# Rescheduling of the next image's group-norm statistics within the per-image pipeline, with neighbouring reorderings on the tensor, scalar, vector and Pool engines

A Trainium2 kernel in raw Bass, reviewed for correctness before it was run.

## The reference

~~~python
import numpy as np
import jax
import jax.numpy as jnp
def _softmax(x, axis=-1):
    return jax.nn.softmax(x, axis=axis)
def _gelu(x):
    return jax.nn.gelu(x, approximate=True)
def _silu(x):
    return jax.nn.silu(x)
def _sigmoid(x):
    return jax.nn.sigmoid(x)
def _layernorm(x, axis=-1, eps=1e-05):
    m = jnp.mean(x, axis=axis, keepdims=True)
    v = jnp.var(x, axis=axis, keepdims=True)
    return (x - m) / jnp.sqrt(v + eps)
def _scatter_add(tgt, idx, src, axis=0):
    return tgt.at[idx].add(src)
def _segment_sum(src, seg, n):
    return jax.ops.segment_sum(src, seg, n)
kernel_name = 'mk_conv_attn_hybrid_d2_conv_nchw512_r2_f0da52'
def setup_inputs(seed: int=0):
    np.random.seed(seed)
    _w = jnp.asarray
    def _rec_inputs():
        import jax
        import jax.numpy as jnp
        _gk = jax.random.key(seed)
        x = 7.22e-05 + 1 * jax.random.normal(jax.random.fold_in(_gk, 1), (16, 256, 32, 32), jnp.float32)
        return x
    x = _rec_inputs()
    def _L0_conv_setup():
        import jax, jax.numpy as jnp
        import numpy as np
        GROUPS = 8
        EPS = 1e-05
        def group_norm(x, w, b, groups=GROUPS, eps=EPS):
            B, C, H, W = x.shape
            xg = x.reshape(B, groups, C // groups, H, W)
            mean = xg.mean(axis=(2, 3, 4), keepdims=True)
            var = xg.var(axis=(2, 3, 4), keepdims=True)
            xg = (xg - mean) * jax.lax.rsqrt(var + eps)
            x = xg.reshape(B, C, H, W)
            return x * w[None, :, None, None] + b[None, :, None, None]
        key = jax.random.key(seed)
        ks = jax.random.split(key, 7)
        C = 256
        x = jax.random.normal(ks[0], (16, C, 32, 32), dtype=jnp.float32)
        norm_w = jnp.ones((C,), dtype=jnp.float32)
        norm_b = jnp.zeros((C,), dtype=jnp.float32)
        s = 1.0 / np.sqrt(C)
        qkv_w = jax.random.uniform(ks[1], (3 * C, C), jnp.float32, -s, s)
        qkv_b = jax.random.uniform(ks[2], (3 * C,), jnp.float32, -s, s)
        proj_w = jax.random.uniform(ks[3], (C, C), jnp.float32, -s, s)
        proj_b = jax.random.uniform(ks[4], (C,), jnp.float32, -s, s)
        return {'x': x, 'norm_w': norm_w, 'norm_b': norm_b, 'qkv_w': qkv_w, 'qkv_b': qkv_b, 'proj_w': proj_w, 'proj_b': proj_b}
    _L0_conv_all = _L0_conv_setup()
    _L0_conv_in = {k: v for k, v in _L0_conv_all.items() if k in ('norm_w', 'norm_b', 'qkv_w', 'qkv_b', 'proj_w', 'proj_b')}
    del _L0_conv_all
    def _L1_attn_setup():
        import jax, jax.numpy as jnp
        import numpy as np
        EPS = 1e-12
        key = jax.random.key(seed)
        x = jax.random.normal(key, (8, 1024, 256), dtype=jnp.float32)
        return {'x': x}
    _L1_attn_all = _L1_attn_setup()
    _L1_attn_in = {k: v for k, v in _L1_attn_all.items() if k in ()}
    del _L1_attn_all
    def _L1_ffn_setup():
        import jax, jax.numpy as jnp
        import numpy as np
        IN_FEATURES = 256
        FEATURES = 256
        BATCH, SEQ = (8, 4096)
        def _ste(x_orig, y_proc):
            return x_orig + jax.lax.stop_gradient(y_proc - x_orig)
        key = jax.random.key(seed)
        kx, kw = jax.random.split(key)
        x = jax.random.normal(kx, (BATCH, SEQ, IN_FEATURES), dtype=jnp.float32)
        weight = jax.random.normal(kw, (IN_FEATURES, FEATURES), dtype=jnp.float32) / np.sqrt(IN_FEATURES)
        bias = jnp.zeros((FEATURES,), dtype=jnp.float32)
        return {'x': x, 'weight': weight, 'bias': bias}
    _L1_ffn_all = _L1_ffn_setup()
    _L1_ffn_in = {k: v for k, v in _L1_ffn_all.items() if k in ('weight', 'bias')}
    del _L1_ffn_all
    return {'x': x, 'L0_conv_norm_w': _L0_conv_in['norm_w'], 'L0_conv_norm_b': _L0_conv_in['norm_b'], 'L0_conv_qkv_w': _L0_conv_in['qkv_w'], 'L0_conv_qkv_b': _L0_conv_in['qkv_b'], 'L0_conv_proj_w': _L0_conv_in['proj_w'], 'L0_conv_proj_b': _L0_conv_in['proj_b'], 'L1_ffn_weight': _L1_ffn_in['weight'], 'L1_ffn_bias': _L1_ffn_in['bias']}
def reference(x, L0_conv_norm_w, L0_conv_norm_b, L0_conv_qkv_w, L0_conv_qkv_b, L0_conv_proj_w, L0_conv_proj_b, L1_ffn_weight, L1_ffn_bias):
    import jax
    import jax.numpy as jnp
    def _L0_conv_ref(x, norm_w, norm_b, qkv_w, qkv_b, proj_w, proj_b):
        import jax, jax.numpy as jnp
        import numpy as np
        GROUPS = 8
        EPS = 1e-05
        def group_norm(x, w, b, groups=GROUPS, eps=EPS):
            B, C, H, W = x.shape
            xg = x.reshape(B, groups, C // groups, H, W)
            mean = xg.mean(axis=(2, 3, 4), keepdims=True)
            var = xg.var(axis=(2, 3, 4), keepdims=True)
            xg = (xg - mean) * jax.lax.rsqrt(var + eps)
            x = xg.reshape(B, C, H, W)
            return x * w[None, :, None, None] + b[None, :, None, None]
        B, C, H, W = x.shape
        h_in = x
        xn = group_norm(x, norm_w, norm_b)
        qkv = jnp.einsum('oc,bchw->bohw', qkv_w, xn) + qkv_b[None, :, None, None]
        q, k, v = jnp.split(qkv, 3, axis=1)
        q = q.reshape(B, C, H * W)
        k = k.reshape(B, C, H * W)
        v = v.reshape(B, C, H * W)
        attn = jnp.einsum('bci,bcj->bij', q, k) / jnp.sqrt(jnp.asarray(C, x.dtype))
        attn = jax.nn.softmax(attn, axis=-1)
        out = jnp.einsum('bij,bcj->bci', attn, v).reshape(B, C, H, W)
        out = jnp.einsum('oc,bchw->bohw', proj_w, out) + proj_b[None, :, None, None]
        return h_in + out
    def _L1_attn_ref(x):
        import jax, jax.numpy as jnp
        import numpy as np
        EPS = 1e-12
        xn = x / (jnp.linalg.norm(x, axis=-1, keepdims=True) + EPS)
        scores = jnp.einsum('bid,bjd->bij', xn, xn)
        scores = scores * scores
        weights = jax.nn.softmax(scores, axis=-1)
        context = jnp.einsum('bij,bjd->bid', weights, x)
        return context
    def _L1_ffn_ref(x, weight, bias):
        import jax, jax.numpy as jnp
        import numpy as np
        IN_FEATURES = 256
        FEATURES = 256
        BATCH, SEQ = (8, 4096)
        def _ste(x_orig, y_proc):
            return x_orig + jax.lax.stop_gradient(y_proc - x_orig)
        weight_centered = weight - jnp.mean(weight)
        weight_bin = jnp.sign(weight_centered)
        weight_bin_ste = _ste(weight, weight_bin)
        scale_gamma = jnp.mean(jnp.abs(weight))
        effective_weight = weight_bin_ste * scale_gamma
        y = jnp.dot(x, effective_weight) + bias
        act_clipped = jnp.clip(y, -1.0, 1.0)
        quant_dequant = jnp.round(act_clipped * 7.0) / 7.0
        return _ste(y, quant_dequant)
    def _gn(v, G=32, eps=1e-05):
        B_, C_, H_, W_ = v.shape
        g = v.reshape(B_, G, C_ // G, H_, W_)
        m = jnp.mean(g, axis=(2, 3, 4), keepdims=True)
        s = jnp.var(g, axis=(2, 3, 4), keepdims=True)
        return ((g - m) / jnp.sqrt(s + eps)).reshape(v.shape)
    def _ln_c(v, eps=1e-06):
        m = jnp.mean(v, axis=1, keepdims=True)
        s = jnp.var(v, axis=1, keepdims=True)
        return (v - m) / jnp.sqrt(s + eps)
    def _ln_t(v, eps=1e-05):
        m = jnp.mean(v, axis=-1, keepdims=True)
        s = jnp.var(v, axis=-1, keepdims=True)
        return (v - m) / jnp.sqrt(s + eps)
    def _to_tokens(v):
        B_, C_, H_, W_ = v.shape
        return v.reshape(B_, C_, H_ * W_).transpose(0, 2, 1)
    def _from_tokens(t, like):
        B_, C_, H_, W_ = like.shape
        return t.transpose(0, 2, 1).reshape(B_, C_, H_, W_)
    x = _L0_conv_ref(x, L0_conv_norm_w, L0_conv_norm_b, L0_conv_qkv_w, L0_conv_qkv_b, L0_conv_proj_w, L0_conv_proj_b)
    t = _to_tokens(x)
    t = t + _L1_attn_ref(_ln_t(t))
    t = t + _L1_ffn_ref(_ln_t(t), L1_ffn_weight, L1_ffn_bias)
    x = _from_tokens(t, x)
    return x
_drawn_inputs = setup_inputs
def setup_inputs(seed=0):
    import zlib
    import numpy as np
    out = dict(_drawn_inputs(seed))
    spreads = {'L0_conv_norm_w': (1.0, 0.6), 'L0_conv_norm_b': (0.0, 0.1), 'L1_ffn_bias': (0.0, 0.1)}
    factors = {}
    for name, (base, spread) in spreads.items():
        noise = np.random.default_rng([zlib.crc32(name.encode()), seed]).standard_normal(out[name].shape)
        drawn = base * np.exp(spread * noise) if base else spread * noise
        out[name] = jnp.asarray(drawn.astype(out[name].dtype))
    for name, factor in factors.items():
        out[name] = (out[name] * factor).astype(out[name].dtype)
    return out
~~~

## The kernel before

This version passed the check below.

Parts that the change does not touch are left out, as marked.

~~~python
import math
from contextlib import ExitStack
import concourse.bass as bass
from concourse import mybir
F32 = mybir.dt.float32
F32R = mybir.dt.float32r
ALU = mybir.AluOpType
ACT = mybir.ActivationFunctionType
AX = mybir.AxisListType
P = 128
BANK = 512
Q = 32
GROUPS = 8
GN_EPS = 1e-5
LN_EPS = 1e-5
NORM_EPS = 1e-12
LEVELS = 7.0
ROUND = 1.5 * 2.0 ** 23
def build(nc, x, norm_w, norm_b, qkv_w, qkv_b, proj_w, proj_b, ffn_w, ffn_b, out):
    B, C, H, W = x.shape
    N = H * W
    KC = C // P
    NT = N // P
    HALF = N // 2
    HT = NT // 2
    ROOT_C = math.sqrt(C)
    DEEP = 4
    PARTS = [(J, 0, (J + 1) * P) for J in range(NT - 1)] + [(NT - 1, 0, HALF), (NT - 1, HALF, N)]
    NP = len(PARTS)
    SQ = P // Q
# ... lines 31 to 33 left out
    SENT = NT - 1
    SENT_OF = [(SENT + 1) // 2, SENT // 2]
    GROUP_OF = [g for g, (n0, n1) in enumerate(GROUPS1) for _ in range(n0, n1)]
# ... lines 37 to 44 left out
    with ExitStack() as ctx:
        def sb(name, shape, dt=F32):
            return ctx.enter_context(nc.sbuf_tensor(name, shape, dt))
        def ps(name, shape):
            return ctx.enter_context(nc.psum_tensor(name, shape, F32))
        def sem(name):
            return ctx.enter_context(nc.semaphore(name))
# ... lines 52 to 98 left out
        e_scratch = nc.dram_tensor("e_scratch", (NT, P, N), F32).ap()
        e2_scratch = nc.dram_tensor("e2_scratch", (len(E2G), P, (NT - 1) * P), F32).ap()
        ln2_scratch = nc.dram_tensor("ln2_scratch", (2, P, N), F32).ap()
# ... lines 102 to 165 left out
        gn_var_up = sem("gn_var_up")
        gn_var = sem("gn_var")
        gn_pool = sem("gn_pool")
        gn_scale = sem("gn_scale")
# ... lines 170 to 180 left out
        v_hi_made = sem("v_hi_made")
        v_made = sem("v_made")
        s1_up = sem("s1_up")
        max_made = sem("max_made")
# ... lines 185 to 199 left out
        ln1_scale = sem("ln1_scale")
        ln1_made = sem("ln1_made")
        val_hi_made = sem("val_hi_made")
        val_made = sem("val_made")
# ... lines 204 to 241 left out
        QKV_LOADS, NORM_LOADS, FFN_LOADS = 16 * 3, 16 * 2, 16 * 3
# ... lines 243 to 245 left out
        PLACES = dict(y=[y_turn, y_turn], tT=[turn, turn])
        LAST = dict(ln2T=[wide[1], turn], y=[y_wide, [narrow[0][:, :], narrow[1][:, :]]], tT=[wide[1], turn])
# ... lines 248 to 269 left out
        def _(sp):
# ... lines 271 to 342 left out
            def front(b, f):
                if f is not None:
                    for hf in range(2):
                        send_ln2(f, hf)
                        fetch_ln2(f, hf)
                for n in range(SENT):
                    send(b, n)
                    fetch(b, n)
                if f is not None:
                    store(f, 0)
                    store(f, 1)
# ... lines 354 to 369 left out
        def _(pe):
# ... lines 371 to 375 left out
            def prepare():
# ... lines 377 to 382 left out
                for k in range(KC):
                    for o in range(KC):
                        pe.matmul(wide[0][:, k * C:(k + 1) * C], qkv_ld[:, o, tile(k)], qkv_ld[:, KC + o, :],
                                  start=o == 0, stop=o == KC - 1)
                pe.wait_ge(gn_var, 1)
                for k in range(KC):
                    for o in range(KC):
# ... lines 390 to 406 left out
                pe.matmul(narrow[1][:, 8:10], ones[:, :], w_sum[:, :], start=True, stop=True).then_inc(prep_pe, 1)
            def group_means(b):
                pe.wait_ge(gn_rows, 2 * b + 2)
                pe.matmul(gn_up, group_mean[:, :], gn_mv[:, :, 0], start=True, stop=True
                          ).then_inc(gn_mean_up, 1)
            def group_vars(b):
                pe.wait_ge(gn_dev, b + 1)
                pe.matmul(gn_up, group_mean[:, :], gn_e[:, :], start=True, stop=True
# ... lines 415 to 425 left out
            def values(b, p):
                if p >= 2:
                    pe.wait_ge(v_made, 4 * b + p - 1)
                for t in (2 * p, 2 * p + 1):
                    o = narrow[p % 2][:, (t % 2) * C:(t % 2 + 1) * C]
# ... lines 431 to 457 left out
            def product1(b, n):
                if n == 0:
                    pe.wait_ge(v_made, 4 * b + 4)
                elif n == 2:
                    pe.wait_ge(t1_made, NT * b + 1)
# ... lines 463 to 480 left out
            def turn_cos(b, g):
                n0, n1 = GROUPS1[g]
                w = (n1 - n0) * P
                if g:
                    pe.wait_ge(cosT_made, N1 * b + g)
                else:
                    pe.wait_ge(t1_made, NT * b + 2)
                pe.wait_ge(cos_made, NT * b + n1)
                for k in range(KC):
                    for n in range(n0, n1):
                        mm = pe.transpose(narrow[1][:, k * w + (n - n0) * P:k * w + (n - n0 + 1) * P],
                                          cos_x[:, n % DEEP, tile(k)], ident[:, :])
# ... lines 493 to 557 left out
            def ffn(f, hf, places=PLACES):
                pe.wait_ge(ln2T_made, 2 * f + hf + 1)
                for m in range(KC):
                    for k in range(KC):
                        for part in (tokT_lo, tokT_hi):
                            mm = pe.matmul(places["y"][hf][m], sign_w[:, k, tile(m)],
                                           part[:, k, hf * HALF:(hf + 1) * HALF],
                                           start=k == 0 and part is tokT_lo, stop=k == KC - 1 and part is tokT_hi)
                mm.then_inc(y_up, 1)
            def turn_t(f, hf, places=PLACES):
                for k in range(KC):
                    for t in range(HT):
                        mm = pe.transpose(places["tT"][hf][:, k * HALF + t * P:k * HALF + (t + 1) * P],
                                          tok[:, HT * hf + t, tile(k)], ident[:, :])
                mm.then_inc(tT_up, 1)
            def front(b, f, more):
                if f is not None:
                    pe.wait_ge(sq2_made, NP * f + NP)
                queries(b, 0)
                if f is None:
                    pe.wait_ge(prep_dve, 8)
                queries(b, 1)
                if f is None:
                    pe.wait_ge(prep_dve, 12)
                else:
                    pe.wait_ge(t2_made, NT * f + NT)
                values(b, 0)
                values(b, 1)
                scores1(b, 0)
                scores1(b, 1)
                values(b, 2)
                values(b, 3)
                if f is not None:
                    ffn(f, 0)
                scores1(b, 2)
                scores1(b, 3)
                if more:
                    pe.wait_ge(v_made, 4 * b + 4)
                    group_means(b + 1)
                if f is not None:
                    pe.wait_ge(y_made, 4 * f + 2)
                    ffn(f, 1)
                scores1(b, 4)
                if more:
                    group_vars(b + 1)
                if f is not None:
                    pe.wait_ge(y_made, 4 * f + 4)
                    turn_t(f, 0)
                product1(b, 0)
                scores1(b, 5)
                if f is not None:
                    pe.wait_ge(out_made, 2 * f + 1)
                    turn_t(f, 1)
                if more:
                    pe.wait_ge(gn_var, b + 2)
                product1(b, 1)
                scores1(b, 6)
                product1(b, 2)
                scores1(b, 7)
                product1(b, 3)
                turn_cos(b, 0)
                if f is not None:
                    pe.wait_ge(out_made, 2 * f + 2)
                turn_last_e1(b)
                product1(b, 4)
                scores2(b, 0)
                scores2(b, 1)
                product1(b, 5)
                product1(b, 6)
                turn_cos(b, 1)
                product1(b, 7)
                scores2(b, 2)
                turn_cos(b, 2)
                scores2(b, 3)
                products2_begin(b)
                scores2(b, 4)
                turn_cos(b, 3)
                scores2(b, 5)
                scores2(b, 6)
                scores2(b, 7)
                scores2(b, 8)
            def back(b):
                products2_end(b)
                for n in range(2, NT):
                    product2(b, n)
            pe.wait_ge(consts_made, 3)
            group_means(0)
            group_vars(0)
            prepare()
            pe.wait_ge(prep_dve, 6)
            front(0, None, True)
            with pe.Fori(1, B - 1) as b:
                back(b - 1)
                front(b, b - 1, True)
            back(B - 2)
            front(B - 1, B - 2, False)
            f = B - 1
            products2_end(f)
            for n in range(2, NT - 2):
                product2(f, n)
            pe.wait_ge(sq2_made, NP * f + NP)
            turn_ln2(f, 0, LAST)
            product2(f, NT - 2)
            product2(f, NT - 1)
            ffn(f, 0, LAST)
            turn_t(f, 0, LAST)
            turn_ln2(f, 1, LAST)
            ffn(f, 1, LAST)
            turn_t(f, 1, LAST)
        @block.scalar
        def _(act):
            def normalise(b, k, again):
                act.wait_ge(gn_scale, b + 1)
                if again:
                    act.wait_ge(e2_written[k], 16 * E2_OF[k] * b)
                act.activation(by_tile(x_norm[:, k]), by_quad(x_raw[:, k]), ACT.Identity, bias=gn_b[:, k:k + 1],
                               scale=gn_a[:, k:k + 1]).then_inc(xn_made, 1)
            def norm_hi(b, k, again):
                act.wait_ge(xn_made, KC * b + k + 1)
                if again:
                    act.wait_ge(s1_up, NT * b)
# ... lines 679 to 684 left out
                act.wait_ge(v_up, 4 * b + p + 1)
                act.activation(v[:, 2 * p:2 * p + 2, 0:C],
                               narrow[p % 2][:, :].rearrange("p (t c) -> p t c", t=2), ACT.Copy
                               ).then_inc(v_hi_made, 1)
            def exp1(b, n):
                act.wait_ge(max_made, NT * b + n + 1)
                if n >= DEEP:
                    act.wait_ge(e1_turned, SENT * b + n - DEEP + 1)
                act.activation(expo[:, n % DEEP], wide[n % 2][:, :], ACT.Exp, bias=neg_max[:, n:n + 1],
                               accum_out=row_sum1[:, n:n + 1]).then_inc(e1_made, 1)
            def e1T_hi(b, n):
                act.wait_ge(e1_landed[n % 2], 16 * SQ * (SENT_OF[n % 2] * b + n // 2 + 1))
                if n >= 3:
                    act.wait_ge(pv1_up, NT * b + n - 2)
                act.activation(eT_hi[n].rearrange("p (n i t) -> p n i t", n=NT, i=SQ),
                               e_back[:, n % 2].rearrange("p i (n t) -> p n i t", n=NT), ACT.Copy
                               ).then_inc(eT_hi_made, 1)
            def e1T_last_hi(b):
                act.wait_ge(eT_last_up, b + 1)
                act.activation(eT_hi[NT - 1], turn[:, :], ACT.Copy).then_inc(eT_last_hi_made, 1)
            def layer_norm1(b, g):
                n0, n1 = GROUPS1[g]
                act.wait_ge(ln1_scale, N1 * b + g + 1)
                if g >= 2:
                    act.wait_ge(val_made, N1 * b + min(g - 1, 2))
                for n in range(n0, n1):
                    act.activation(ln_x[:, n % DEEP], tok[:, n], ACT.Identity, bias=ln_shift[:, n:n + 1],
                                   scale=ln_r[:, n:n + 1]).then_inc(ln1_made, 1)
            def value_rows(b, g):
                n0, n1 = GROUPS1[g]
                act.wait_ge(ln1_made, NT * b + n1)
                r0 = n0 % DEEP
                act.activation(val[:, n0:n1, 0:C], ln_x[:, r0:r0 + n1 - n0], ACT.Copy).then_inc(val_hi_made, 1)
            def unit_rows(b, g):
                n0, n1 = GROUPS1[g]
                act.wait_ge(len_steps, 3 * (N1 * b + g + 1))
                if g >= 2:
                    act.wait_ge(cosT_up, N1 * b + min(g - 1, 2))
                for n in range(n0, n1):
                    act.activation(cos_x[:, n % DEEP], ln_x[:, n % DEEP], ACT.Copy, scale=len_i[:, n:n + 1]
                                   ).then_inc(cos_made, 1)
            def layer_norm2(b, n):
                act.wait_ge(ln2_scale, N2 * b + [g for g, (n0, n1) in enumerate(GROUPS2) if n0 <= n < n1][0] + 1)
                act.activation(ln2[:, n], tok[:, n], ACT.Identity, bias=ln2_shift[:, n:n + 1],
                               scale=ln2_r[:, n:n + 1]).then_inc(ln2_made, 1)
            def cosT_hi(b, g):
                n0, n1 = GROUPS1[g]
                w = (n1 - n0) * P
                act.wait_ge(cosT_up, N1 * b + g + 1)
                act.activation(tokT_hi[:, :, n0 * P:n1 * P], narrow[1][:, 0:KC * w].rearrange("p (k t) -> p k t", k=KC),
                               ACT.Copy).then_inc(cosT_hi_made, 1)
            def square2(b, u):
                J, c0, c1 = PARTS[u]
                act.wait_ge(s2_up, NP * b + u + 1)
                if J == DEEP - 1:
                    act.wait_ge(eT_last_up, b + 1)
                elif J < DEEP:
                    act.wait_ge(e1_turned, SENT * b + DEEP + J + 1)
                if J >= DEEP:
                    act.wait_ge(p_made, (NT - 1) * b + J - DEEP + 1)
                if J > DEEP:
                    act.wait_ge(e2_turned, (NT - 1) * b + J - DEEP)
                e = expo[:, J % DEEP, c0:c1]
                act.activation(e, wide[J % 2][:, offset(J) + c0:offset(J) + c1], ACT.Square, scale=1.0 / C
                               ).then_inc(sq2_made, 1)
            def exp2(b, u):
                J, c0, c1 = PARTS[u]
                act.wait_ge(sq2_made, NP * b + u + 1)
                e = expo[:, J % DEEP, c0:c1]
                act.activation(e, e, ACT.Exp).then_inc(e2_made, 1)
            def e2T_hi(b, J):
                g, m = E2G_OF[J], e2_first(J)
                act.wait_ge(e2_landed[e2_slot(g)], 16 * SQ * e2_count(b, g))
# ... lines 758 to 779 left out
            def front(b, f, more, reuse=True):
                if f is not None:
                    layer_norm2(f, 4)
                    layer_norm2(f, 5)
                query_hi(b, 0)
                if f is not None:
                    layer_norm2(f, 6)
                    layer_norm2(f, 7)
                query_hi(b, 1)
                value_hi(b, 0)
                value_hi(b, 1)
                if f is not None:
                    ln2T_hi(f, 0)
                exp1(b, 0)
                exp1(b, 1)
                if f is not None:
                    ln2T_hi(f, 1)
                value_hi(b, 2)
                value_hi(b, 3)
                if f is not None:
                    ffn_out(f, 0, reuse)
                exp1(b, 2)
                e1T_hi(b, 0)
                if f is not None:
                    ffn_out(f, 1, reuse)
                exp1(b, 3)
                e1T_hi(b, 1)
                exp1(b, 4)
                e1T_hi(b, 2)
                exp1(b, 5)
                e1T_hi(b, 3)
                layer_norm1(b, 0)
                value_rows(b, 0)
                exp1(b, 6)
                unit_rows(b, 0)
                e1T_hi(b, 4)
                exp1(b, 7)
                cosT_hi(b, 0)
                e1T_hi(b, 5)
                e1T_last_hi(b)
                e1T_hi(b, 6)
                square2(b, 0)
                exp2(b, 0)
                square2(b, 1)
                exp2(b, 1)
                layer_norm1(b, 1)
                value_rows(b, 1)
                unit_rows(b, 1)
                cosT_hi(b, 1)
                layer_norm1(b, 2)
                value_rows(b, 2)
                unit_rows(b, 2)
                square2(b, 2)
                cosT_hi(b, 2)
                exp2(b, 2)
                layer_norm1(b, 3)
                square2(b, 3)
                exp2(b, 3)
                unit_rows(b, 3)
                square2(b, 4)
                exp2(b, 4)
                cosT_hi(b, 3)
                value_rows(b, 3)
                square2(b, 5)
                exp2(b, 5)
                square2(b, 6)
                exp2(b, 6)
                e2T_hi(b, 1)
                e2T_hi(b, 2)
                square2(b, 7)
                exp2(b, 7)
                square2(b, 8)
                exp2(b, 8)
            def back(b, more):
                e2T_hi(b, 3)
                e2T_hi(b, 4)
                e2T_hi(b, 5)
                normalise(b + 1, 0, again=True)
                norm_hi(b + 1, 0, again=True)
                e2T_hi(b, 6)
                normalise(b + 1, 1, again=True)
                norm_hi(b + 1, 1, again=True)
                e2T_hi(b, 7)
                for n in range(HT):
                    layer_norm2(b, n)
            act.wait_ge(prep_pe, 1)
            act.activation(projT, turn[:, 0:KC * C].rearrange("p (t c) -> p t c", c=C), ACT.Copy
                           ).then_inc(prep_act, 1)
            for k in range(KC):
                normalise(0, k, False)
                norm_hi(0, k, False)
            act.wait_ge(ffn_loaded, FFN_LOADS)
            act.activation(abs_w, ffn_ld, ACT.Abs, accum_out=w_sum[:, 1:2]).then_inc(prep_act, 1)
            act.wait_ge(prep_dve, 4)
            front(0, None, True)
# ... lines 875 to 893 left out
        def _(dve):
# ... lines 895 to 928 left out
            def signs():
# ... lines 930 to 936 left out
                dve.tensor_tensor(sign_w[:, :, :], above, below, ALU.subtract).then_inc(prep_dve, 1)
            def gn_sums(b, k):
                dve.wait_ge(x_loaded[k], 16 * b + 16)
                for s in range(2):
                    dve.bn_stats(gn_stats[:, k, s, :], x_raw[:, k, s * BANK:(s + 1) * BANK]).then_inc(gn_stats_made, 1)
                aside(gn_stats_made, 4 * b + 2 * k + 2)
                dve.bn_aggr(gn_mv[:, k, :], gn_stats[:, k, :, :]).then_inc(gn_rows, 1)
            def gn_deviation(b):
                dve.wait_ge(gn_mean_up, b + 1)
                dve.tensor_copy(gn_m[:, :], gn_up).then_inc(gn_steps, 1)
# ... lines 947 to 951 left out
                dve.tensor_add(gn_e[:, :], gn_e[:, :], gn_mv[:, :, 1]).then_inc(gn_dev, 1)
            def gn_variance(b):
                dve.wait_ge(gn_var_up, b + 1)
                dve.tensor_scalar(gn_v[:, :], gn_up, GN_EPS, None, ALU.add).then_inc(gn_var, 1)
            def x_tokens(b, g):
                dve.wait_ge(quad_biased, 2 * b + g + 1)
# ... lines 958 to 964 left out
            def value_lo(b, p):
                dve.wait_ge(v_hi_made, 4 * b + p + 1)
                dve.tensor_sub(v[:, 2 * p:2 * p + 2, C:2 * C], narrow[p % 2][:, :].rearrange("p (t c) -> p t c", t=2),
                               v[:, 2 * p:2 * p + 2, 0:C].bitcast(F32)).then_inc(v_made, 1)
            def row_max(b, n):
                dve.wait_ge(s1_up, NT * b + n + 1)
                dve.tensor_reduce(neg_max[:, n:n + 1], wide[n % 2][:, :], AX.X, ALU.max, negate=True
                                  ).then_inc(max_made, 1)
            def e1_turn(b, n, f=None):
                dve.wait_ge(e1_made, NT * b + n + 1)
                if f is not None:
                    dve.wait_ge(ln2_written[n], 16 * (f + 1))
                if n >= 2:
# ... lines 978 to 1003 left out
            def cosT_lo(b, g):
                n0, n1 = GROUPS1[g]
                w = (n1 - n0) * P
                dve.wait_ge(cosT_hi_made, N1 * b + g + 1)
                dve.tensor_sub(tokT_lo[:, :, n0 * P:n1 * P], narrow[1][:, 0:KC * w].rearrange("p (k t) -> p k t", k=KC),
                               tokT_hi[:, :, n0 * P:n1 * P].bitcast(F32)).then_inc(cosT_made, 1)
            def e2_hi(b, u):
                J, c0, c1 = PARTS[u]
# ... lines 1012 to 1056 left out
            def ln2T_lo(f, hf):
                dve.wait_ge(ln2T_hi_made, 2 * f + hf + 1)
                for k in range(KC):
                    hi = tokT_hi[:, k, hf * HALF:(hf + 1) * HALF].rearrange("p (n q t) -> p n q t", q=SQ, t=Q)
                    lo = tokT_lo[:, k, hf * HALF:(hf + 1) * HALF].rearrange("p (n q t) -> p n q t", q=SQ, t=Q)
                    last = dve.tensor_sub(
                        lo, ln2_back[hf].rearrange("p (q k n t) -> p k n q t", q=SQ, k=KC, t=Q)[:, k], hi.bitcast(F32))
                last.then_inc(ln2T_made, 1)
            def ln2T_lo_last(f, hf, places):
                dve.wait_ge(ln2T_hi_made, 2 * f + hf + 1)
                s = slice(hf * HALF, (hf + 1) * HALF)
                dve.tensor_sub(tokT_lo[:, :, s], places["ln2T"][hf][:, :].rearrange("p (k t) -> p k t", k=KC),
                               tokT_hi[:, :, s].bitcast(F32)).then_inc(ln2T_made, 1)
            def clip(f, hf):
                dve.wait_ge(y_made, 4 * f + 2 * hf + 2)
                dve.tensor_scalar(y_sb[:, hf], y_sb[:, hf], 1.0, -1.0, ALU.min, ALU.max).then_inc(clip_made, 1)
            def quantise(f, hf):
                i = 2 * f + hf
                dve.wait_ge(clip_made, i + 1)
                dve.tensor_scalar(y_sb[:, hf], y_sb[:, hf], LEVELS, ROUND, ALU.mult, ALU.add).then_inc(q_steps, 1)
                dve.wait_ge(q_steps, i + 1)
                dve.tensor_scalar(y_sb[:, hf], y_sb[:, hf], -ROUND, 1.0 / LEVELS, ALU.add, ALU.mult
                                  ).then_inc(q_made, 1)
            def output(f, hf, places=PLACES):
                dve.wait_ge(tT_up, 2 * f + hf + 1)
                dve.wait_ge(q_made, 2 * f + hf + 1)
                for k in range(KC):
                    y = by_quad(y_sb[:, hf, k])
                    last = dve.tensor_tensor(y, by_tile(places["tT"][hf][:, k * HALF:(k + 1) * HALF]), y, ALU.add)
                last.then_inc(out_made, 1)
            def front(b, f, more):
                if f is None:
                    dve.wait_ge(prep_dve, 9)
                    dve.transpose(quad_bias[:, :, :], out_bias[:, :].rearrange("p (cb cc) -> p cb cc", cc=Q)
                                  ).then_inc(quad_bias_made, 1)
                    signs()
                if more:
                    gn_sums(b + 1, 0)
                query_lo(b, 0)
                if f is not None:
                    ln2_turn(f, 1)
                query_lo(b, 1)
                value_lo(b, 0)
                value_lo(b, 1)
                if f is None:
                    dve.wait_ge(prep_act, 2)
                x_tokens(b, 0)
                row_max(b, 0)
                if f is not None:
                    ln2T_lo(f, 0)
                e1_turn(b, 0, f)
                row_max(b, 1)
                x_tokens(b, 1)
                e1_turn(b, 1, f)
                value_lo(b, 2)
                value_lo(b, 3)
                if more:
                    gn_sums(b + 1, 1)
                if f is not None:
                    ln2T_lo(f, 1)
                row_max(b, 2)
                if f is not None:
                    clip(f, 0)
                e1_turn(b, 2)
                row_max(b, 3)
                if more:
                    gn_deviation(b + 1)
                e1T_lo(b, 0)
                e1_turn(b, 3)
                if f is not None:
                    clip(f, 1)
                row_max(b, 4)
                if more:
                    gn_variance(b + 1)
                if f is not None:
                    output(f, 0)
                e1_turn(b, 4)
                e1T_lo(b, 1)
                residual1(b, 0)
                row_max(b, 5)
                e1T_lo(b, 2)
                e1_turn(b, 5)
                residual1(b, 1)
                if f is not None:
                    output(f, 1)
                row_max(b, 6)
                e1T_lo(b, 3)
                e1_turn(b, 6)
                row_max(b, 7)
                e1T_lo(b, 4)
                cosT_lo(b, 0)
                e1T_lo(b, 5)
                residual1(b, 2)
                residual1(b, 3)
                e1T_last_lo(b)
                e1T_lo(b, 6)
                residual1(b, 4)
                residual1(b, 5)
                e2_hi(b, 0)
                e2_hi(b, 1)
                residual1(b, 6)
                cosT_lo(b, 1)
                residual1(b, 7)
                cosT_lo(b, 2)
                e2_turn(b, 1)
                e2_hi(b, 2)
                e2_turn(b, 2)
                e2_hi(b, 3)
                e2_turn(b, 3)
                cosT_lo(b, 3)
                e2_hi(b, 4)
                e2_turn(b, 4)
                e2_hi(b, 5)
                e2_turn(b, 5)
                e2_hi(b, 6)
                e2_turn(b, 6)
                e2T_lo(b, 1)
                e2T_lo(b, 2)
                e2_hi(b, 7)
                e2_last_lo(b, 7)
                e2_hi(b, 8)
                e2T_lo(b, 3)
                e2T_lo(b, 4)
                e2_turn(b, 7)
                e2_last_lo(b, 8)
                e2T_lo(b, 5)
            def back(b):
                for n in range(3):
                    residual2(b, n)
                e2T_lo(b, 6)
                residual2(b, 3)
                e2T_lo(b, 7)
                for n in range(HT, NT):
                    residual2(b, n)
                ln2_turn(b, 0)
            for k in range(KC):
                gn_sums(0, k)
            gn_deviation(0)
            gn_variance(0)
            prepare()
            front(0, None, True)
            with dve.Fori(1, B - 1) as b:
                back(b - 1)
                front(b, b - 1, True)
            back(B - 2)
            front(B - 1, B - 2, False)
            f = B - 1
            for n in range(3):
                residual2(f, n)
            e2T_lo(f, 6)
            residual2(f, 3)
            e2T_lo(f, 7)
            residual2(f, 4)
# ... lines 1210 to 1215 left out
            quantise(f, 0)
            output(f, 0, LAST)
            clip(f, 1)
            quantise(f, 1)
            output(f, 1, LAST)
        @block.gpsimd
        def _(pool):
            def prepare():
# ... lines 1224 to 1241 left out
                pool.affine_select(out=g, in_=g, compare_op=ALU.is_ge, fill=0.0, base=size - 1,
                                   pattern=[[size, P // size], [0, size]], channel_multiplier=-1
                                   ).then_inc(consts_made, 1)
            def gn_coefficients(b):
                i = 3 * b + 1
                pool.wait_ge(gn_var, b + 1)
                pool.tensor_tensor(gn_r[:, :], gn_v[:, :], minus_half[:, 0:KC], ALU.pow).then_inc(gn_pool, 1)
                pool.wait_ge(gn_pool, i + 1)
# ... lines 1250 to 1257 left out
            def coefficients(i, rows, group, mv_made, mv, v, inv, neg, shift, steps, scale_made):
                n0, n1 = group
                cols, one = slice(n0, n1), slice(0, n1 - n0)
                pool.wait_ge(mv_made, rows)
                pool.tensor_add(v[:, cols], mv[:, cols, 1], ln_eps[:, one]).then_inc(steps, 1)
# ... lines 1263 to 1267 left out
            def layer_norm1(b, g):
                n0, n1 = GROUPS1[g]
                i, cols, one, w = N1 * b + g, slice(n0, n1), slice(0, n1 - n0), n1 - n0
                pool.wait_ge(ln1_mv_made, NT * b + n1)
                pool.tensor_add(var_pair[:, :, cols],
                                ln_mv[:, cols, 1:2].rearrange("p n o -> p o n").broadcast_to([P, 2, w]),
# ... lines 1274 to 1280 left out
            def lengths(b, g):
                n0, n1 = GROUPS1[g]
                i, cols, one = N1 * b + g, slice(n0, n1), slice(0, n1 - n0)
                pool.tensor_mul(len_x[:, cols], root_pair[:, 1, cols], ln_r[:, cols]).then_inc(len_steps, 1)
                pool.wait_ge(len_steps, 3 * i + 1)
# ... lines 1286 to 1288 left out
            def value_lo(b, g):
                n0, n1 = GROUPS1[g]
                r0 = n0 % DEEP
                pool.wait_ge(val_hi_made, N1 * b + g + 1)
                pool.tensor_sub(val[:, n0:n1, C + 2:2 * C + 2], ln_x[:, r0:r0 + n1 - n0],
                                val[:, n0:n1, 0:C].bitcast(F32)).then_inc(val_made, 1)
            def e2_lo(b, J):
                row = slice(0, (J + 1) * P)
                pool.wait_ge(p_hi_made, NP * b + J + 1)
                if J < 2:
                    pool.wait_ge(pv1_up, NT * b + 6)
                pool.tensor_sub(prob[:, 1, J, row], expo[:, J % DEEP, row], prob[:, 0, J, row].bitcast(F32)
                                ).then_inc(p_made, 1)
            def bias_quads(b, g):
                pool.wait_ge(quad_loaded, 16 * SQ * (b + 1))
                pool.tensor_tensor(e_back[:, g], e_back[:, g],
                                   quad_bias[:, SQ * g:SQ * (g + 1), 0:1].broadcast_to([P, SQ, NT * Q]),
                                   ALU.add).then_inc(quad_biased, 1)
            def layer_norm2(b, g):
                coefficients(N2 * b + g, NT * b + GROUPS2[g][1], GROUPS2[g], ln2_mv_made, ln2_mv, ln2_v, ln2_r,
                             ln2_neg, ln2_shift, ln2_pool, ln2_scale)
            def aside(hf, semaphore, value):
                pool.wait_ge(semaphore, value)
                pool.tensor_mul(carrier_p[:, hf:hf + 1], ones[:, 0:1], ones[:, 0:1])
            def quantise(f, hf):
                i = 2 * f + hf
                aside(hf, clip_made, i + 1)
                pool.tensor_scalar(y_sb[:, hf], y_sb[:, hf], LEVELS, ROUND, ALU.mult, ALU.add).then_inc(q_steps, 1)
                aside(hf, q_steps, i + 1)
                pool.tensor_scalar(y_sb[:, hf], y_sb[:, hf], -ROUND, 1.0 / LEVELS, ALU.add, ALU.mult
                                   ).then_inc(q_made, 1)
            def front(b, f, more):
                if f is not None:
                    quantise(f, 0)
                if f is not None:
                    quantise(f, 1)
                if more:
                    gn_coefficients(b + 1)
                layer_norm1(b, 0)
                lengths(b, 0)
                value_lo(b, 0)
                layer_norm1(b, 1)
                lengths(b, 1)
                value_lo(b, 1)
                layer_norm1(b, 2)
                lengths(b, 2)
                e2_lo(b, 0)
                e2_lo(b, 1)
                layer_norm1(b, 3)
                lengths(b, 3)
                value_lo(b, 2)
                e2_lo(b, 2)
                e2_lo(b, 3)
                e2_lo(b, 4)
                value_lo(b, 3)
                e2_lo(b, 5)
                e2_lo(b, 6)
            def back(b, more):
                if more:
                    for k in range(KC):
                        norm_lo(b + 1, k)
                    bias_quads(b + 1, 0)
                for g in range(N2):
                    layer_norm2(b, g)
                if more:
                    bias_quads(b + 1, 1)
            prepare()
            pool.wait_ge(norm_loaded, NORM_LOADS)
            gn_coefficients(0)
            pool.wait_ge(quad_bias_made, 1)
            for g in range(2):
                bias_quads(0, g)
            front(0, None, True)
            with pool.Fori(1, B - 1) as b:
                back(b - 1, True)
                front(b, b - 1, True)
            back(B - 2, True)
            front(B - 1, B - 2, False)
            back(B - 1, False)
_INS = ['x', 'L0_conv_norm_w', 'L0_conv_norm_b', 'L0_conv_qkv_w', 'L0_conv_qkv_b', 'L0_conv_proj_w',
        'L0_conv_proj_b', 'L1_ffn_weight', 'L1_ffn_bias']
def kernel(**inputs):
    import numpy as np
    import concourse.bacc as bacc
    from concourse import mybir as mb
    from concourse.bass_utils import run_bass_kernel_spmd as run
    nc = bacc.Bacc("TRN2", target_bir_lowering=False, num_devices=1)
    arrays, args = {}, []
    for name in _INS:
        a = np.ascontiguousarray(inputs[name])
        arrays[f"in_{name}"] = a
        args.append(nc.dram_tensor(f"in_{name}", a.shape, mb.dt.from_np(a.dtype), kind="ExternalInput").ap())
    shape = arrays["in_x"].shape
    out = nc.dram_tensor("out", shape, mb.dt.from_np(np.dtype("float32")), kind="ExternalOutput").ap()
# ... lines 1383 to 1385 left out
~~~

## The change

The group-norm statistics of image b+1 move from the start of `front(b, …)`, where the vector engine is busy with softmax rows, to the second-attention phase. They are still ready before `normalise(b + 1, …)` in `back(b)`. The two small group matmuls now run around `scores2(b, 7)` and `scores2(b, 8)`, the Pool coefficients close Pool's `front`, and the PSUM guard on `gn_var` goes in front of `product2(b, 3)`. `unit_rows(b, 3)` moves earlier to free the last cosine transpose sooner, and `output(f, 1)` moves behind `e1_turn(b, 6)`.

~~~diff
--- before.py
+++ after.py
@@ -590,27 +590,20 @@
                 if f is not None:
                     ffn(f, 0)
                 scores1(b, 2)
                 scores1(b, 3)
-                if more:
-                    pe.wait_ge(v_made, 4 * b + 4)
-                    group_means(b + 1)
                 if f is not None:
                     pe.wait_ge(y_made, 4 * f + 2)
                     ffn(f, 1)
                 scores1(b, 4)
-                if more:
-                    group_vars(b + 1)
                 if f is not None:
                     pe.wait_ge(y_made, 4 * f + 4)
                     turn_t(f, 0)
                 product1(b, 0)
                 scores1(b, 5)
                 if f is not None:
                     pe.wait_ge(out_made, 2 * f + 1)
                     turn_t(f, 1)
-                if more:
-                    pe.wait_ge(gn_var, b + 2)
                 product1(b, 1)
                 scores1(b, 6)
                 product1(b, 2)
                 scores1(b, 7)
@@ -633,13 +626,19 @@
                 scores2(b, 4)
                 turn_cos(b, 3)
                 scores2(b, 5)
                 scores2(b, 6)
+                if more:
+                    group_means(b + 1)
                 scores2(b, 7)
                 scores2(b, 8)
+                if more:
+                    group_vars(b + 1)
             def back(b):
                 products2_end(b)
                 for n in range(2, NT):
+                    if n == 3:
+                        pe.wait_ge(gn_var, b + 2)
                     product2(b, n)
             pe.wait_ge(consts_made, 3)
             group_means(0)
             group_vars(0)
@@ -717,8 +716,9 @@
                 act.activation(val[:, n0:n1, 0:C], ln_x[:, r0:r0 + n1 - n0], ACT.Copy).then_inc(val_hi_made, 1)
             def unit_rows(b, g):
                 n0, n1 = GROUPS1[g]
                 act.wait_ge(len_steps, 3 * (N1 * b + g + 1))
+                act.wait_ge(ln1_made, NT * b + n1)
                 if g >= 2:
                     act.wait_ge(cosT_up, N1 * b + min(g - 1, 2))
                 for n in range(n0, n1):
                     act.activation(cos_x[:, n % DEEP], ln_x[:, n % DEEP], ACT.Copy, scale=len_i[:, n:n + 1]
@@ -832,11 +832,11 @@
                 square2(b, 2)
                 cosT_hi(b, 2)
                 exp2(b, 2)
                 layer_norm1(b, 3)
+                unit_rows(b, 3)
                 square2(b, 3)
                 exp2(b, 3)
-                unit_rows(b, 3)
                 square2(b, 4)
                 exp2(b, 4)
                 cosT_hi(b, 3)
                 value_rows(b, 3)
@@ -1089,10 +1089,8 @@
                     dve.wait_ge(prep_dve, 9)
                     dve.transpose(quad_bias[:, :, :], out_bias[:, :].rearrange("p (cb cc) -> p cb cc", cc=Q)
                                   ).then_inc(quad_bias_made, 1)
                     signs()
-                if more:
-                    gn_sums(b + 1, 0)
                 query_lo(b, 0)
                 if f is not None:
                     ln2_turn(f, 1)
                 query_lo(b, 1)
@@ -1109,26 +1107,20 @@
                 x_tokens(b, 1)
                 e1_turn(b, 1, f)
                 value_lo(b, 2)
                 value_lo(b, 3)
-                if more:
-                    gn_sums(b + 1, 1)
                 if f is not None:
                     ln2T_lo(f, 1)
                 row_max(b, 2)
                 if f is not None:
                     clip(f, 0)
                 e1_turn(b, 2)
                 row_max(b, 3)
-                if more:
-                    gn_deviation(b + 1)
                 e1T_lo(b, 0)
                 e1_turn(b, 3)
                 if f is not None:
                     clip(f, 1)
                 row_max(b, 4)
-                if more:
-                    gn_variance(b + 1)
                 if f is not None:
                     output(f, 0)
                 e1_turn(b, 4)
                 e1T_lo(b, 1)
@@ -1136,13 +1128,13 @@
                 row_max(b, 5)
                 e1T_lo(b, 2)
                 e1_turn(b, 5)
                 residual1(b, 1)
-                if f is not None:
-                    output(f, 1)
                 row_max(b, 6)
                 e1T_lo(b, 3)
                 e1_turn(b, 6)
+                if f is not None:
+                    output(f, 1)
                 row_max(b, 7)
                 e1T_lo(b, 4)
                 cosT_lo(b, 0)
                 e1T_lo(b, 5)
@@ -1155,11 +1147,15 @@
                 e2_hi(b, 0)
                 e2_hi(b, 1)
                 residual1(b, 6)
                 cosT_lo(b, 1)
+                if more:
+                    gn_sums(b + 1, 0)
                 residual1(b, 7)
                 cosT_lo(b, 2)
                 e2_turn(b, 1)
+                if more:
+                    gn_sums(b + 1, 1)
                 e2_hi(b, 2)
                 e2_turn(b, 2)
                 e2_hi(b, 3)
                 e2_turn(b, 3)
@@ -1167,10 +1163,14 @@
                 e2_hi(b, 4)
                 e2_turn(b, 4)
                 e2_hi(b, 5)
                 e2_turn(b, 5)
+                if more:
+                    gn_deviation(b + 1)
                 e2_hi(b, 6)
                 e2_turn(b, 6)
+                if more:
+                    gn_variance(b + 1)
                 e2T_lo(b, 1)
                 e2T_lo(b, 2)
                 e2_hi(b, 7)
                 e2_last_lo(b, 7)
@@ -1321,10 +1321,8 @@
                 if f is not None:
                     quantise(f, 0)
                 if f is not None:
                     quantise(f, 1)
-                if more:
-                    gn_coefficients(b + 1)
                 layer_norm1(b, 0)
                 lengths(b, 0)
                 value_lo(b, 0)
                 layer_norm1(b, 1)
@@ -1342,8 +1340,10 @@
                 e2_lo(b, 4)
                 value_lo(b, 3)
                 e2_lo(b, 5)
                 e2_lo(b, 6)
+                if more:
+                    gn_coefficients(b + 1)
             def back(b, more):
                 if more:
                     for k in range(KC):
                         norm_lo(b + 1, k)
~~~

## The check

The check is the build for the chip, then a run in the instruction-level simulator with its race detector on. The run must end, and the outputs must be finite and agree with the reference within bounds. The ways it can end:

A. it passes
B. a data race: two accesses to the same memory (SBUF, PSUM or DRAM) that nothing orders, a PSUM bank conflict among them
C. a semaphore race: a wait that different increments can meet, or an increment or clear that is not ordered with a wait and can change what the wait sees
D. deadlock or hang: instructions wait on each other for ever, whether the build finds the cycle, the simulator stops, or the run times out
E. NaN or inf turns up in an output or on the way
F. wrong values: finite, but they differ from the reference by more than the check allows
G. a read of memory that was never written or still holds another tile's data, or an access out of bounds
H. the build refuses the kernel: no space, an operand or instruction that the hardware rules do not allow, or a check of the builder such as low-precision accumulation
I. the chip stops the program with an error

## The review, before the run

**PSUM home of `gn_up` (highest risk).** Its definition is not shown. The old guards, `v_made, 4 * b + 4` before it and `gn_var` before `product1(b, 1)`, point to `narrow[1]`. `turn_cos(b, 0)` writes `narrow[1]` and waits for `t1_made, NT * b + 2`, so `product1(b, 1)` lived there too.

- The last user before `group_means(b + 1)` is now `turn_cos(b, 3)`, read by `cosT_hi` and `cosT_lo`.
- `KC * w` must fit 512 columns, so four groups over eight tiles means two tiles each. Tile 6 is in group 3.
- `scores2(b, 6)` needs `tokT_lo` of that tile, hence `cosT_made` at 4b+4. That increment follows the last read of `narrow[1]`. The wait itself lies in lines not shown.
- `group_vars` waits for `gn_dev`, which comes after `gn_deviation` has copied `gn_up`.
- The next writer must follow `gn_variance`. `products2_begin` runs before `turn_cos(b, 3)`, so products 0 and 1 cannot be open in `narrow[1]`. The guard at `n == 3` fits product 3 in `narrow[1]`. The placement of `product2(b, 2)` cannot be seen and deserves the least trust.

**Counts of `gn_var`.** `gn_variance` runs for images 0 to B-1, one increment each. `back(b - 1)` in the loop waits for b+1, produced in `front(b - 1, …, True)`. `back(B - 2)` waits for B, produced in the last loop trip. The tail for B-1 uses no such wait. `gn_rows`, `gn_stats_made`, `gn_steps` and `gn_pool` keep their per-image order and totals.

**Cycles through the new waits.**

- `gn_deviation` stands after `e2_turn(b, 5)` and needs PE past `scores2(b, 6)`. That needs `square2(4)` and `cosT_lo(3)`, which need only earlier vector work.
- `gn_variance` stands after `e2_turn(b, 6)` and needs `scores2(b, 8)`. Freeing `wide[1]` takes `square2(5)`, hence `p_made` 2 and `e2_turned` 1, both long past. A stricter wait on `square2(6)` takes `p_made` 3 and `e2_turned` 2, both past by then too.
- `group_vars` precedes `products2_end`, so PE needs no `e2T_lo` that stands behind `gn_variance`.
- Pool's `gn_coefficients` follows `e2_lo(6)`, whose input comes from `e2_hi(6)`. ACT consumes the `gn_scale` of image b+1 only in `back`. No cycle.

**`output(f, 1)` later.** Before it DVE needs `row_max(6)`, `e1T_lo(3)` and `e1_turn(6)`. These rest on `scores1(6)`, `exp1(6)` and `product1(1)`; of these PE issues `scores1(6)` and `product1(1)`, both before its `out_made, 2 * f + 2` wait. That wait still protects `turn` before `turn_last_e1`. `residual1(b, 4)` still follows `output(f, 1)`, so `turn_t(f, 1)` has finished with tokens 4 to 7.

**`unit_rows(b, 3)` earlier.** It used to sit behind `exp2(3)`. The added `act.wait_ge(ln1_made, NT * b + n1)` now orders the same-engine read of `ln_x`. `cos_x` slots 2 and 3 were last used by group 1, and `cosT_up` at 4b+2 covers that. Pool issues `lengths(b, 3)` directly after `layer_norm1(b, 3)`, without needing `square2(3)`.

**Removed waits.** The passing version's last image, `front(B - 1, B - 2, False)`, already ran without the early group-norm waits, so product 1 and the softmax rows did not lean on them. For image 0, `product1(b, 0)` still waits for `v_made`.

**Reuse of small buffers.** `gn_mv` and `gn_e` are rewritten only after DVE waited for `gn_mean_up` and `gn_var_up` of the previous image. `gn_m` and `gn_v` were read by Pool before `gn_scale`. `normalise`, the queries and the row maxima then carry that order to DVE. The old `gn_a` and `gn_b` are read well before Pool reaches the end of `front(b)`.

**`x_raw`.** It must hold image b+1 until `normalise` in `back(b)` anyway, so a later `gn_sums` does not lengthen its life. The next load can only follow that normalisation.

**Numerics, shapes and dtypes.** These are unchanged: the same instructions run in another order.

Chances: A 85%, B 7%, C 1%, D 4%, E 0.5%, F 1%, G 0.5%, H 0.5%, I 0.5%.
Forecast: A.

## The result

The version passed the check.

## An earlier try

An earlier version of this change failed with a data race:

~~~text
RaceCondition: Single-core race (core 0)
READ(ln_x) without proper synchronization with prior op WRITE(ln_x) which is Activation instruction #53, but this READ is only synchronized with Activation instructions through #50.
Prior Instruction I-3226 : ACT Activation wait:S[val_made]>=2 out=[dt.float32@ln_x_set+512:[[1024, 128], [1, 256]]] in=[dt.float32@tok_set+1536:[[2048, 128], [1, 256]], dt.float32@ln_shift_set+6:[[8, 128], [1, 1]], dt.float32@root_pair_set+6:[[16, 128], [1, 1]], 0] func=ActivationFunctionType.Identity  update:S[ln1_made]++1
Current Instruction I-3230 : ACT Activation wait:S[cosT_up]>=2 out=[dt.float32@cos_x_set+512:[[1024, 128], [1, 256]]] in=[dt.float32@ln_x_set+512:[[1024, 128], [1, 256]], 0, dt.float32@len_i_set+6:[[8, 128], [1, 1]], 0] func=ActivationFunctionType.Copy  update:S[cos_made]++1
~~~

From that version to this one:

~~~diff
--- before.py
+++ after.py
@@ -711,18 +711,19 @@
                                    scale=ln_r[:, n:n + 1]).then_inc(ln1_made, 1)
             def value_rows(b, g):
                 n0, n1 = GROUPS1[g]
                 act.wait_ge(ln1_made, NT * b + n1)
                 r0 = n0 % DEEP
                 act.activation(val[:, n0:n1, 0:C], ln_x[:, r0:r0 + n1 - n0], ACT.Copy).then_inc(val_hi_made, 1)
             def unit_rows(b, g):
                 n0, n1 = GROUPS1[g]
                 act.wait_ge(len_steps, 3 * (N1 * b + g + 1))
+                act.wait_ge(ln1_made, NT * b + n1)
                 if g >= 2:
                     act.wait_ge(cosT_up, N1 * b + min(g - 1, 2))
                 for n in range(n0, n1):
                     act.activation(cos_x[:, n % DEEP], ln_x[:, n % DEEP], ACT.Copy, scale=len_i[:, n:n + 1]
                                    ).then_inc(cos_made, 1)
             def layer_norm2(b, n):
                 act.wait_ge(ln2_scale, N2 * b + [g for g, (n0, n1) in enumerate(GROUPS2) if n0 <= n < n1][0] + 1)
                 act.activation(ln2[:, n], tok[:, n], ACT.Identity, bias=ln2_shift[:, n:n + 1],
                                scale=ln2_r[:, n:n + 1]).then_inc(ln2_made, 1)
~~~

## Which parts matter

Each of these was run through the same check:

- the change without its part at lines 594 to 612 (from `if more:`) of the kernel before: deadlocked ("DeadlockException: Deadlock detected! / simulate(): machine quiescent with 50 timeline(s) still parked — deadlock: /   core 0 I-3162: parked on SemWait { wait: SyncWait { sync_type: semaphore, id: 133, ant_name: Some("max_made"), wait_mode: sem_ge_imm, wait_value: Some(5), wait_reg: None }, receive_overhead_ns: 4 }")
- the change without its part at lines 637 to 721 (from `scores2(b, 7)`) of the kernel before: failed with a data race ("RaceCondition: Single-core race (core 0) / READ(ln_x) without proper synchronization with prior op WRITE(ln_x) which is Activation instruction #53, but this READ is only synchronized with Activation instructions through #50. / Prior Instruction I-3210 : ACT Activation wait:S[val_made]>=2 out=[dt.float32@ln_x_set+512:[[1024, 128], [1, 256]]] in=[dt.float32@tok_set+1536:[[2048, 128], [1, 256]], dt.float32@ln_shift_set+6:[[8, 128], [1, 1]], dt.float32@root_pair_set+6:[[16, 128], [1, 1]], 0] func=ActivationFunctionType.Identity  update:S[ln1_made]++1")
- the change without its part at lines 836 to 1114 (from `square2(b, 3)`) of the kernel before: failed with a data race ("RaceCondition: Single-core race (core 0) / WRITE(carrier) without proper synchronization with prior op WRITE(carrier) which is DVE instruction #106, but this WRITE is only synchronized with DVE instructions through #105. / Prior Instruction I-4274 : DVE Memset wait:S[ln1_stats_made]>=7 out=[dt.float32@carrier_set:[[1, 128], [1, 1]]] mode=Const constant=0 ")

## Why

The risky places are four. The runs shown decide three of them in part.

**`ln_x` on the scalar engine.** `layer_norm1(b, 3)` writes `ln_x` and `unit_rows(b, 3)` now reads it directly after.
- Before the change, `square2(b, 3)` and `exp2(b, 3)` stood between them. `exp2` waits for `sq2_made`, which the scalar engine raises itself after the `ln_x` writes, so that wait ordered the read by accident.
- Groups 0 to 2 have `value_rows(b, g)` in front of `unit_rows`, and its `ln1_made` wait covers them. For group 3 `value_rows(b, 3)` comes later.
- The line that holds is `act.wait_ge(ln1_made, NT * b + n1)`.

The earlier try differs from this version by that one line and raced. The offset `tok_set+1536` is tile 6 at 256 elements per tile. `val_made` at 2 and `cosT_up` at 2 give image 0, group 3. The run without lines 637 to 721 also lacks the line and reports the same `ln_x` race.

**The cycle between PE and DVE.** The early group matmuls had to go together with the early `gn_sums`. In the run without the removals at lines 594 to 612:
- In PE code order `group_means(1)` stands before `scores1(0, 4)`. It waits for `gn_rows` at 4, and image 0 supplies only 2.
- In DVE code order `row_max(0, 4)` stands before the new `gn_sums(1, 0)`. It waits for `scores1(0, 4)`.
- So PE waits for DVE's `gn_sums`, while DVE waits for PE's `scores1(0, 4)`.

The printed waiter, `max_made` at 5, fits `exp1(0, 4)`, since 8·0 + 4 + 1 = 5. The text shows one of 50 parked timelines, so PE's own stop is read from the code. In the passing version `group_means` comes after `scores2(b, 6)`, and both `gn_sums` calls sit earlier in DVE order than `gn_deviation(b + 1)`, which waits for it.

**The count of `gn_stats_made`.** `gn_sums` calls `aside(gn_stats_made, 4 * b + 2 * k + 2)` before `bn_aggr`. The run without lines 836 to 1114 kept the early `gn_sums` calls as well as the late ones, and raced on two writes of `carrier`.
- The printed prior write waits for `ln1_stats_made` at 7. That fits tile 6 of image 0, so `residual1(0, 6)`, which stands before the late `gn_sums(1, 0)` with `cosT_lo(0, 1)` between them.
- The late call waits for 4 + 0 + 2 = 6. Image 0 gives 4 and the early calls 4 more, so 8 is there already and the wait does not order the late call's write after that earlier one.
- With one call per image and `k`, 6 is reached only by the `bn_stats` issued after that earlier write.

The second instruction is not printed and the DVE `aside` is left out above, so this is an inference that fits the numbers. That run also puts `unit_rows(b, 3)` back in its old place, so it says nothing about the new place.

**The PSUM home of `gn_up`.** `pe.wait_ge(gn_var, b + 2)` before `product2(b, 3)` keeps that product and the PE work after it behind `gn_variance`; that no earlier PE write lands in the bank of `gn_up` cannot be seen in the lines shown. Its counts agree: `gn_variance` runs once per image for 0 to B-1, `back(b - 1)` asks for b + 1, and `back(B - 2)` asks for B.

The pass shows that the arrangement holds under this check. No run drops this guard alone: the run without lines 637 to 721 drops it too, but stops on `ln_x` first. Dropping only the guard is not run, and the bank's address is not shown.

Also not run alone: the later `output(f, 1)` and the later `gn_coefficients`. The review's code argument for them is consistent with the pass, and no more than that.

## On a chip

A simulator pass does not show behaviour or speed on silicon; nothing shown ran on a chip. The Trainium skill's PSUM page says two engines on one bank and quadrant at once raise an error notification there, so the unseen placement of `gn_up` and `product2` rests on the simulator's check alone.

## The review in hindsight

The forecast was right. The step with the most direct evidence behind it was "The added `act.wait_ge(ln1_made, NT * b + n1)` now orders the same-engine read of `ln_x`", together with "It used to sit behind `exp2(3)`". The earlier try confirms the first: without that line the read races in its new place. The kernel before, which passed without the line, agrees with the second.

The section on cycles was also sound. It placed `gn_deviation` and `gn_variance` against the `scores2` calls with numbers. The deadlock run turns on the place of PE's group matmuls against DVE's `gn_sums`, a pair which that section does not name.

One passage is right but brief. It says the semaphores "keep their per-image order and totals", but draws no consequence from the total. The shown line `aside(gn_stats_made, 4 * b + 2 * k + 2)` depends on it, and the run that doubled the calls raced on `carrier`. The body of the DVE `aside` is left out above, so this is an omission and not a mistake.

The place given least trust, where `product2(b, 2)` lands, is tested only by the pass as a whole.

## What to carry to other kernels

When an instruction moves forward past others on the same engine, check which of the skipped waits ordered it after its producer. Here a wait of `exp2` on the engine's own semaphore was doing that work, and an explicit wait had to replace it. When a producer moves later, check every engine's wait for it in the same change, move those that now stand too early, and compare the code orders, or two engines can each wait for something behind the other's stop. A wait on a counted semaphore no longer orders an instruction after its own producer if extra increments have already met it, so count the calls per trip after a move.
